# A change to a kernel

A Trainium2 kernel in Tile for eight cores. Each change is traced through the code before it is run; then its result is given, and at the end why.

## The inputs

From the reference program:

~~~python
kernel_name = 'mk_seq_postln_d1_jaxref_r4_2717a1'
~~~

The reference program's inputs, by name, type and shape, before any split over the cores:

~~~text
L0_attn_x: bfloat16 [16, 1024, 256]
L0_attn_Wq: bfloat16 [256, 256]
L0_attn_bq: bfloat16 [256]
L0_attn_Wk: bfloat16 [256, 256]
L0_attn_bk: bfloat16 [256]
L0_attn_Wv: bfloat16 [256, 256]
L0_attn_bv: bfloat16 [256]
L0_attn_Wo: bfloat16 [256, 256]
L0_attn_bo: bfloat16 [256]
L0_ffn_W1: bfloat16 [1024, 256]
L0_ffn_b1: bfloat16 [1024]
L0_ffn_W2: bfloat16 [256, 1024]
L0_ffn_b2: bfloat16 [256]
~~~

## The kernel

This version passes the check below.

~~~python
import math
import numpy as np
import ml_dtypes
import concourse.bass as bass
from concourse import mybir
BF = mybir.dt.bfloat16
F32 = mybir.dt.float32
AF = mybir.ActivationFunctionType
OP = mybir.AluOpType
AX = mybir.AxisListType
PSUM = bass.MemoryType.PSUM
B, S, D, H, HD, DFF = 2, 1024, 256, 16, 16, 1024
EPS_LN = 1e-5
EPS_Q = 1e-5
ALPHA = 1.3
VW = 32
def input_shard_spec():
    return {"L0_attn_x": (("core_a", "core_b", "hbm"), None, None)}
def _tables():
    inv = 1.0 / 10000.0 ** (np.arange(0, HD, 2, dtype=np.float32) / HD)
    fr = np.outer(np.arange(S, dtype=np.float32), inv.astype(np.float32))
    cos, sin = np.cos(fr), np.sin(fr)
    j = (np.arange(128) % HD) // 2
    sign = np.where(np.arange(128) % 2 == 0, -1.0, 1.0)
    ct = cos[:, j].T.astype(np.float32)
    st = (sin[:, j].T * sign[:, None]).astype(np.float32)
    tab = np.stack([ct.reshape(128, 2, 512), st.reshape(128, 2, 512)], axis=2)
    return np.ascontiguousarray(tab.reshape(128, 2048))
def _selectors():
    p = np.arange(128)
    r = p % 32
    sel = np.zeros((128, 8 + 256), np.float32)
    for par in range(2):
        own = (r // 16) == par
        slot = r == (16 if par == 0 else 0)
        sel[:, par * 4 + 0] = own
        sel[:, par * 4 + 1] = slot
        sel[:, par * 4 + 2] = ~slot
        for i in range(128):
            if own[i]:
                sel[i, 8 + par * 128 + (i // 32) * 32 + (16 if par == 0 else 0)] = -ALPHA / 256.0
    return sel
def kernel(tc, ins, outs):
    nc = tc.nc
    x_d = ins["L0_attn_x"]
    out_d = outs[0]
    bf = ml_dtypes.bfloat16
    idm_np = np.zeros((128, 256), np.float32)
    idm_np[:, 0:128] = np.eye(128)
    idm_np[np.arange(128) ^ 1, 128 + np.arange(128)] = 1.0
    idm_d = nc.inline_tensor(idm_np.astype(bf), name="c_idm")
    tab_d = nc.inline_tensor(_tables(), name="c_tab")
    sel_d = nc.inline_tensor(_selectors(), name="c_sel")
    import contextlib
    es = contextlib.ExitStack()
    with es:
        const = es.enter_context(tc.tile_pool(name="const", bufs=1))
        big = es.enter_context(tc.tile_pool(name="big", bufs=1))
        work = es.enter_context(tc.tile_pool(name="work", bufs=2))
        ptp = es.enter_context(tc.tile_pool(name="ptp", bufs=3))
        small = es.enter_context(tc.tile_pool(name="small", bufs=4))
        ps_s = es.enter_context(tc.tile_pool(name="ps_s", bufs=1, space=PSUM))
        ps_o = es.enter_context(tc.tile_pool(name="ps_o", bufs=1, space=PSUM))
        ps_m = es.enter_context(tc.tile_pool(name="ps_m", bufs=2, space=PSUM))
        idm = const.tile([128, 2, 128], BF, name="idm")
        nc.scalar.dma_start(out=idm[:], in_=idm_d[:, :].rearrange("p (r e) -> p r e", r=2))
        ident, swap = idm[:, 0, :], idm[:, 1, :]
        w_nat = {nm: work.tile([128, 2, D], BF, name=f"wn_{nm}", bufs=1) for nm in ("q", "k", "v", "o")}
        def load_w(eng, nm):
            eng.dma_start(out=w_nat[nm][:], in_=ins[f"L0_attn_W{nm}"][:, :].rearrange("(t p) d -> p t d", p=128))
        xs = [[big.tile([128, 4, D], BF, name=f"xs{b}{n}") for n in range(2)] for b in range(B)]
        def load_x(eng, b, n):
            eng.dma_start(out=xs[b][n][:], in_=x_d[b, n * 512:(n + 1) * 512, :].rearrange("(t p) d -> p t d", p=128))
        tab = [const.tile([128, 2, 512], F32, name=f"tab{n}") for n in range(2)]
        bcol = const.tile([128, 3, 2], BF, name="bcol")
        sel = const.tile([128, 8 + 256], F32, name="sel")
        load_w(nc.sync, "k")
        load_x(nc.sync, 0, 0)
        load_w(nc.scalar, "q")
        nc.scalar.dma_start(out=tab[0][:], in_=tab_d[:, 0:1024].rearrange("p (r s) -> p r s", r=2))
        for i, nm in ((0, "q"), (1, "k")):
            nc.gpsimd.dma_start(out=bcol[:, i, :], in_=ins[f"L0_attn_b{nm}"][:].rearrange("(m p) -> p m", p=128))
        load_x(nc.sync, 0, 1)
        nc.sync.dma_start(out=sel[:], in_=sel_d[:, :])
        nc.sync.dma_start(out=tab[1][:], in_=tab_d[:, 1024:2048].rearrange("p (r s) -> p r s", r=2))
        load_w(nc.sync, "v")
        load_w(nc.sync, "o")
        for n in range(2):
            load_x(nc.sync, 1, n)
        w1n = work.tile([128, 8, D], BF, name="w1n", bufs=1)
        nc.sync.dma_start(out=w1n[:], in_=ins["L0_ffn_W1"][:, :].rearrange("(t p) d -> p t d", p=128))
        w2n = work.tile([128, 2, DFF], BF, name="w2n", bufs=1)
        nc.sync.dma_start(out=w2n[:], in_=ins["L0_ffn_W2"][:, :].rearrange("(t p) f -> p t f", p=128))
        warm = const.tile([128, 1], F32, name="warm")
        nc.vector.memset(warm[:], 0.0)
        nc.scalar.activation(out=warm[:], in_=warm[:], func=AF.Exp)
        ones_row = const.tile([1, 128], BF, name="ones_row")
        nc.gpsimd.memset(ones_row[:], 1.0)
        ones_sq = const.tile([128, 128], F32, name="ones_sq")
        nc.gpsimd.memset(ones_sq[:], 1.0)
        mhalf = const.tile([128, 2], F32, name="mhalf")
        nc.gpsimd.memset(mhalf[:], -0.5)
        V, kT, qT, xT = [], [], [], []
        for b in range(B):
            v_ = [big.tile([128, 2, H, VW], BF, name=f"V{b}{t}") for t in range(4)]
            for t in v_:
                nc.gpsimd.memset(t[:, :, :, HD + 1:VW], 0.0)
                nc.gpsimd.memset(t[:, :, :, HD:HD + 1], 1.0)
            V.append(v_)
            kT.append([[big.tile([128, 512], BF, name=f"kT{b}{g}{n}") for n in range(2)] for g in range(4)])
            qT.append([[big.tile([128, 512], BF, name=f"qT{b}{g}{n}") for n in range(2)] for g in range(4)])
            xT.append([big.tile([128, 2, 512], BF, name=f"xT{b}{n}") for n in range(2)])
        nc.gpsimd.dma_start(out=bcol[:, 2, :], in_=ins["L0_attn_bv"][:].rearrange("(m p) -> p m", p=128))
        b1c = const.tile([128, 8], BF, name="b1c")
        nc.gpsimd.dma_start(out=b1c[:], in_=ins["L0_ffn_b1"][:].rearrange("(m p) -> p m", p=128))
        rows = const.tile([1, 2, D], BF, name="rows")
        nc.gpsimd.dma_start(out=rows[:, 0, :], in_=ins["L0_attn_bo"][:].rearrange("(o d) -> o d", o=1))
        nc.gpsimd.dma_start(out=rows[:, 1, :], in_=ins["L0_ffn_b2"][:].rearrange("(o d) -> o d", o=1))
        def msb():
            return ps_m.tile([128, 512], F32, name="ms")
        def msbf(shape):
            return ps_m.tile(shape, BF, name="ms")
        def pro():
            turn[0] ^= 1
            return ps_s.tile([128, 3 - turn[0], 512], F32, name=f"sc{turn[0]}")
        def probf():
            turn[0] ^= 1
            return ps_s.tile([128, 3 - turn[0], 1024], BF, name=f"sc{turn[0]}")
        turn = [1]
        wT = {}
        for nm in ("q", "k"):
            wT[nm] = [const.tile([128, 2, 2, 128], BF, name=f"wT_{nm}{m}") for m in range(2)]
        def prep_qk(nm, m, early=False):
            w = w_nat[nm]
            t = wT[nm][m]
            ps = probf()[:, 0, 0:512] if early else msbf([128, 512])[:]
            for r in range(2):
                for c in range(2):
                    o = (r * 2 + c) * 128
                    nc.tensor.transpose(ps[:, o:o + 128], w[:, m, c * 128:(c + 1) * 128], idm[:, r, :])
            dst = t[:].rearrange("p r c e -> p (r c e)")
            if early:
                nc.scalar.copy(out=dst, in_=ps)
            else:
                nc.vector.tensor_copy(out=dst, in_=ps)
        def prep_plain(nm, eng=None):
            w = w_nat[nm]
            t = const.tile([128, 2, D], BF, name=f"wT_{nm}")
            ps = msbf([128, 2, D])
            for c in range(2):
                for et in range(2):
                    nc.tensor.transpose(ps[:, c, et * 128:(et + 1) * 128], w[:, et, c * 128:(c + 1) * 128], ident)
            if eng is nc.scalar:
                nc.scalar.copy(out=t[:], in_=ps[:])
            else:
                nc.vector.tensor_copy(out=t[:], in_=ps[:])
            wT[nm] = t
        def xt_piece(b, n, early=False):
            ps = probf()[:, 0:2, 0:512] if early else msbf([128, 2, 512])[:]
            for c in range(2):
                for t in range(4):
                    nc.tensor.transpose(ps[:, c, t * 128:(t + 1) * 128], xs[b][n][:, t, c * 128:(c + 1) * 128], ident)
            if early:
                nc.scalar.copy(out=xT[b][n][:, 0, :], in_=ps[:, 0, :])
                nc.vector.tensor_copy(out=xT[b][n][:, 1, :], in_=ps[:, 1, :])
            else:
                nc.vector.tensor_copy(out=xT[b][n][:], in_=ps)
        bias2 = const.tile([128, 2, 2, 2], F32, name="bias2")
        def prep_bias():
            ps = msb()
            for r in range(2):
                nc.tensor.matmul(ps[:, r * 4:r * 4 + 4], idm[:, r, :], bcol[:, 0:2, :].rearrange("p i m -> p (i m)"), start=True, stop=True)
            nc.vector.tensor_copy(out=bias2[:].rearrange("p i r m -> p r i m"), in_=ps[:, 0:8].rearrange("p (r i m) -> p r i m", r=2, i=2))
        bo_bc = const.tile([128, D], F32, name="bo_bc")
        b2_bc = const.tile([128, D], F32, name="b2_bc")
        def prep_rows():
            bvb = const.tile([128, 2, 128], BF, name="bvb")
            for c in range(2):
                nc.gpsimd.tensor_copy(out=bvb[:, c, :], in_=bcol[:, 2, c:c + 1].to_broadcast([128, 128]))
            yield
            ps = msb()
            for c in range(2):
                nc.tensor.matmul(ps[:, 0:D], bvb[:, c, :], wT["o"][:, c, :], start=(c == 0), stop=False)
            nc.tensor.matmul(ps[:, 0:D], ones_row[:], rows[:, 0, :], start=False, stop=True)
            nc.vector.tensor_copy(out=bo_bc[:], in_=ps[:, 0:D])
            yield
            ps = msb()
            nc.tensor.matmul(ps[:, 0:D], ones_row[:], rows[:, 1, :], start=True, stop=True)
            nc.vector.tensor_copy(out=b2_bc[:], in_=ps[:, 0:D])
            yield
        comp = {}
        def proj(b, nm, m, n, early=False):
            i = 0 if nm == "q" else 1
            cp = work.tile([128, 512], BF, name=f"cp_{nm}{m}{n}", bufs=1)
            comp[(b, nm, m, n)] = cp
            ab = []
            big_ps = pro() if early else None
            for r in range(2):
                ps = big_ps[:, r, :] if early else msb()[:]
                for c in range(2):
                    nc.tensor.matmul(ps, wT[nm][m][:, r, c, :], xT[b][n][:, c, :], start=(c == 0), stop=(c == 1))
                t = work.tile([128, 512], F32, name=f"rope{r}")
                nc.vector.scalar_tensor_tensor(out=t[:], in0=ps, scalar=bias2[:, i, r, m:m + 1], in1=tab[n][:, r, :], op0=OP.add, op1=OP.mult)
                ab.append(t)
                if r == 0:
                    yield
            eng = nc.vector if early else nc.gpsimd
            eng.tensor_tensor(out=cp[:], in0=ab[0][:], in1=ab[1][:], op=OP.add)
            yield
        def k_split(b, m, par, n):
            nc.vector.tensor_scalar(out=kT[b][m * 2 + par][n][:], in0=comp[(b, "k", m, n)][:], scalar1=sel[:, par * 4:par * 4 + 1], scalar2=sel[:, par * 4 + 1:par * 4 + 2], op0=OP.mult, op1=OP.add)
        wsel = {}
        def wsel_piece(b, m):
            ks = small.tile([128, 1], F32, name="ks")
            nc.vector.tensor_reduce(out=ks[:], in_=comp[(b, "k", m, 0)][:, 0:256], axis=AX.X, op=OP.add, apply_absolute_value=True)
            w = work.tile([128, 2, 128], BF, name=f"wsel{m}", bufs=1)
            nc.vector.tensor_scalar(out=w[:].rearrange("p a e -> p (a e)"), in0=sel[:, 8:264], scalar1=ks[:], scalar2=None, op0=OP.mult)
            wsel[(b, m)] = w
        absq = {}
        def abs_piece(b, m, n):
            aq = work.tile([128, 512], BF, name=f"aq{m}", bufs=1)
            cq = comp[(b, "q", m, n)]
            nc.vector.scalar_tensor_tensor(out=aq[:], in0=cq[:], scalar=-1.0, in1=cq[:], op0=OP.mult, op1=OP.max)
            absq[(b, m, n)] = aq
        def q_split(b, m, par, n, early=False):
            ps = pro()[:, 0, :] if early else msb()[:]
            nc.tensor.matmul(ps, wsel[(b, m)][:, par, :], absq[(b, m, n)][:], start=True, stop=True)
            nc.vector.scalar_tensor_tensor(out=qT[b][m * 2 + par][n][:], in0=comp[(b, "q", m, n)][:], scalar=sel[:, par * 4 + 2:par * 4 + 3], in1=ps, op0=OP.mult, op1=OP.add)
        def v_piece(b, t2):
            ps = msb()
            for u in range(2):
                t = t2 * 2 + u
                for c in range(2):
                    nc.tensor.matmul(ps[:, u * D:(u + 1) * D], xT[b][t // 4][:, c, (t % 4) * 128:(t % 4 + 1) * 128], wT["v"][:, c, :], start=(c == 0), stop=(c == 1))
            nc.vector.tensor_copy(out=V[b][t2][:, :, :, 0:HD], in_=ps[:].rearrange("p (u h d) -> p u h d", u=2, d=HD))
        w1T = const.tile([128, 2, DFF], BF, name="w1T")
        w2T = const.tile([128, 8, D], BF, name="w2T")
        qw = {}
        def quant(src, n, nm):
            s = small.tile([128, 2], F32, name="gs")
            flat = src[:].rearrange("p a b -> p (a b)")
            for hf in range(2):
                nc.vector.tensor_reduce(out=s[:, hf:hf + 1], in_=flat[:, hf * 1024:(hf + 1) * 1024], axis=AX.X, op=OP.add, apply_absolute_value=True)
                yield
            ps = msb()
            nc.tensor.matmul(ps[:, 0:2], ones_sq[:], s[:], start=True, stop=True)
            th = const.tile([128, 4], F32, name=f"th_{nm}")
            nc.vector.tensor_reduce(out=th[:, 2:3], in_=ps[:, 0:2], axis=AX.X, op=OP.add)
            nc.vector.tensor_scalar(out=th[:, 0:1], in0=th[:, 2:3], scalar1=0.5 / n, scalar2=0.5 * EPS_Q, op0=OP.mult, op1=OP.add)
            nc.vector.tensor_scalar(out=th[:, 1:2], in0=th[:, 0:1], scalar1=-1.0, scalar2=None, op0=OP.mult)
            yield
            neg = work.tile([128, 2048], BF, name="qneg", bufs=1)
            q = work.tile(list(src.shape), BF, name=f"qw_{nm}", bufs=1)
            qf = q[:].rearrange("p a b -> p (a b)")
            nc.vector.tensor_scalar(out=neg[:], in0=flat, scalar1=th[:, 1:2], scalar2=None, op0=OP.is_lt)
            yield
            nc.vector.tensor_scalar(out=qf, in0=flat, scalar1=th[:, 0:1], scalar2=None, op0=OP.is_gt)
            yield
            nc.gpsimd.tensor_tensor(out=qf, in0=qf, in1=neg[:], op=OP.subtract)
            yield
            qw[nm] = q
        def late_prep():
            prep_plain("o")
            yield
            yield from prep_rows()
            yield from quant(w1n, 1024.0 * 256.0, "w1")
            yield from quant(w2n, 1024.0 * 256.0, "w2")
            for c in range(2):
                ps = msbf([128, DFF])
                for t in range(8):
                    nc.tensor.transpose(ps[:, t * 128:(t + 1) * 128], qw["w1"][:, t, c * 128:(c + 1) * 128], ident)
                nc.vector.tensor_copy(out=w1T[:, c, :], in_=ps[:])
                yield
            for hf in range(2):
                ps = msbf([128, 4, D])
                for f in range(4):
                    for dt_ in range(2):
                        ft = hf * 4 + f
                        nc.tensor.transpose(ps[:, f, dt_ * 128:(dt_ + 1) * 128], qw["w2"][:, dt_, ft * 128:(ft + 1) * 128], ident)
                nc.vector.tensor_copy(out=w2T[:, hf * 4:(hf + 1) * 4, :], in_=ps[:])
                yield
        units = [(b, qc, g, kt, j) for b in range(B) for qc in range(2) for g in range(4) for kt in range(8) for j in range(4)]
        steps = []
        while sum(map(len, steps)) < len(units):
            at = sum(map(len, steps))
            steps.append(units[at:at + (2 if len(steps) % 2 else 3)])
        nsteps = len(steps)
        per = nsteps // 4
        rden = const.tile([128, 16, 16], F32, name="rden")
        o_t, pts, acc = {}, {}, {}
        def scores(i):
            us = steps[i]
            W = 3 - i % 2
            ps = ps_s.tile([128, W, 512], F32, name=f"sc{i % 2}")
            for a, (b, qc, g, kt, j) in enumerate(us):
                r = slice(32 * j, 32 * j + 32)
                nc.tensor.matmul(ps[:, a, :], kT[b][g][kt // 4][r, (kt % 4) * 128:(kt % 4 + 1) * 128], qT[b][g][qc][r, :], start=True, stop=True)
            pt = ptp.tile([128, W, 512], BF, name=f"pt{i % 2}")
            nc.scalar.activation(out=pt[:, 0:len(us), :], in_=ps[:, 0:len(us), :], func=AF.Exp, scale=0.25)
            for a, u in enumerate(us):
                pts[u] = pt[:, a, :]
        def pv(u):
            b, qc, g, kt, j = u
            pt = pts.pop(u)
            first = kt == 0 and j == 0
            if first:
                acc[(b, qc, g)] = (ps_o.tile([128, 4, 4, VW], F32, name="acc"), [])
            a, st = acc[(b, qc, g)]
            h = (g // 2) * 8 + 2 * j + g % 2
            for qt in range(4):
                is_st = first and qt == 0
                ins_ = nc.tensor.matmul(
                    a[:, qt, j, :], pt[:, qt * 128:(qt + 1) * 128], V[b][kt // 2][:, kt % 2, h, :],
                    start=is_st, stop=(kt == 7 and j == 3 and qt == 3), skip_group_check=True)
                if is_st:
                    st.append(ins_)
                elif kt == 0:
                    tc.add_manual_dep(ins_.ins, st[0].ins.name, mybir.DependencyInfo(mybir.DependencyClass.NoSync, mybir.DependencyReason.DATA), reason="bank start")
            if kt == 7 and j == 3:
                if g == 0:
                    o_t[(b, qc)] = work.tile([128, 4, D], BF, name="o_t")
                o = o_t[(b, qc)]
                r = rden[:, (b * 2 + qc) * 4 + g, :].rearrange("p (a c) -> p a c", a=4)
                nc.vector.reciprocal(out=r, in_=a[:, :, :, HD])
                ov = o[:].rearrange("p q (m j e d) -> p q m j e d", m=2, j=4, e=2)[:, :, g // 2, :, g % 2, :]
                nc.vector.tensor_tensor(out=ov, in0=a[:, :, :, 0:HD], in1=r.unsqueeze(3).to_broadcast([128, 4, 4, HD]), op=OP.mult)
        def rstd_of(mv):
            r = small.tile([128, 2], F32, name="rstd")
            nc.gpsimd.tensor_scalar(out=r[:], in0=mv[:, :, 1], scalar1=EPS_LN, scalar2=None, op0=OP.add)
            nc.gpsimd.tensor_tensor(out=r[:], in0=r[:], in1=mhalf[:], op=OP.pow)
            return r
        def tail(b, qc):
            o = o_t[(b, qc)]
            x_ = xs[b][qc]
            xb = work.tile([128, 4, D], F32, name="xb", bufs=1)
            for qt in range(4):
                nc.gpsimd.tensor_tensor(out=xb[:, qt, :], in0=x_[:, qt, :], in1=bo_bc[:], op=OP.add)
            ps = msbf([128, 2, 512])
            for qt in range(4):
                for c in range(2):
                    nc.tensor.transpose(ps[:, c, qt * 128:(qt + 1) * 128], o[:, qt, c * 128:(c + 1) * 128], ident)
            oT = work.tile([128, 2, 512], BF, name="oT")
            nc.vector.tensor_copy(out=oT[:], in_=ps[:])
            yield
            x1 = work.tile([128, 4, D], BF, name="x1")
            xr = work.tile([128, 4, D], F32, name="xb", bufs=1)
            pend = []
            def norm(pair, t, mv, r, dst):
                for u in range(2):
                    nc.vector.tensor_scalar(out=dst[:, pair * 2 + u, :], in0=t[:, u, :], scalar1=mv[:, u, 0:1], scalar2=r[:, u:u + 1], op0=OP.subtract, op1=OP.mult)
            def stats(ps, res, pair):
                t = work.tile([128, 2, D], F32, name="t1")
                nc.vector.tensor_tensor(out=t[:], in0=ps[:].rearrange("p (u d) -> p u d", u=2), in1=res[:, pair * 2:pair * 2 + 2, :], op=OP.add)
                mv = small.tile([128, 2, 2], F32, name="mv")
                for u in range(2):
                    bs = small.tile([128, 6], F32, name="bs")
                    nc.vector.bn_stats(out=bs[:], in_=t[:, u, :])
                    nc.vector.bn_aggr(out=mv[:, u, :], in_=bs[:])
                return t, mv, rstd_of(mv)
            for pair in range(2):
                ps = msb()
                for u in range(2):
                    qt = pair * 2 + u
                    for c in range(2):
                        nc.tensor.matmul(ps[:, u * D:(u + 1) * D], oT[:, c, qt * 128:(qt + 1) * 128], wT["o"][:, c, :], start=(c == 0), stop=(c == 1))
                pend.append((pair,) + stats(ps, xb, pair))
                yield
            for pair in range(2):
                pr_, t, mv, r = pend[pair]
                norm(pair, t, mv, r, x1)
                for u in range(2):
                    qt = pair * 2 + u
                    nc.gpsimd.tensor_tensor(out=xr[:, qt, :], in0=x1[:, qt, :], in1=b2_bc[:], op=OP.add)
                yield
            ps = msbf([128, 2, 512])
            for qt in range(4):
                for c in range(2):
                    nc.tensor.transpose(ps[:, c, qt * 128:(qt + 1) * 128], x1[:, qt, c * 128:(c + 1) * 128], ident)
            x1T = work.tile([128, 2, 512], BF, name="x1T")
            nc.vector.tensor_copy(out=x1T[:], in_=ps[:])
            yield
            hT = work.tile([128, 8, 512], BF, name="hT", bufs=1)
            for f in range(8):
                ps = msb()
                for c in range(2):
                    nc.tensor.matmul(ps[:], w1T[:, c, f * 128:(f + 1) * 128], x1T[:, c, :], start=(c == 0), stop=(c == 1))
                nc.vector.tensor_scalar(out=hT[:, f, :], in0=ps[:], scalar1=b1c[:, f:f + 1], scalar2=0.0, op0=OP.add, op1=OP.max)
                yield
            ob = work.tile([128, 4, D], BF, name="ob")
            pend = []
            for pair in range(2):
                ps = msb()
                n = 0
                for u in range(2):
                    qt = pair * 2 + u
                    for f in range(8):
                        nc.tensor.matmul(ps[:, u * D:(u + 1) * D], hT[:, f, qt * 128:(qt + 1) * 128], w2T[:, f, :], start=(f == 0), stop=(f == 7))
                        n += 1
                        if n % 4 == 0 and n < 16:
                            yield
                pend.append((pair,) + stats(ps, xr, pair))
                yield
            for pair in range(2):
                pr_, t, mv, r = pend[pair]
                norm(pair, t, mv, r, ob)
            send(b, qc, ob)
            yield
        outv = out_d[:, :, :].rearrange("(r b) (c t p) d -> b c p r t d", b=2, c=2, p=128)
        def send(b, qc, ob):
            ev = work.tile([128, 8, 4, D], BF, name="ev", bufs=1)
            with tc.collective(replica_groups=[list(range(8))], shared_outs=[ev[:]], sems=1) as cc:
                (recv,) = cc.sems
                cc.remote_dma_broadcast_einops(ev[:].rearrange("p r t d -> p r (t d)"), ob[:].rearrange("p t d -> p (t d)"), remote_sem=recv, repeat="R p f -> S p R f")
                cc.wait_inc(recv, 16, acquire=[ev[:]])
            for r in range(8):
                (nc.sync if r % 2 else nc.scalar if (b, qc) == (1, 1) else nc.sync).dma_start(out=outv[b, qc][:, r], in_=ev[:, r, :, :])
        def drain(gen):
            for _ in gen:
                pass
        es.enter_context(tc.manual_schedule(engines={mybir.EngineType.PE, mybir.EngineType.Activation, mybir.EngineType.DVE}))
        prep_qk("k", 0, early=True)
        prep_bias()
        prep_qk("q", 0, early=True)
        xt_piece(0, 0, early=True)
        drain(proj(0, "k", 0, 0, early=True))
        drain(proj(0, "q", 0, 0, early=True))
        k_split(0, 0, 0, 0)
        wsel_piece(0, 0)
        abs_piece(0, 0, 0)
        q_split(0, 0, 0, 0, early=True)
        xt_piece(0, 1, early=True)
        prep_plain("v", nc.scalar)
        drain(proj(0, "k", 0, 1, early=True))
        k_split(0, 0, 0, 1)
        v_piece(0, 0)
        def rest0():
            b = 0
            v_piece(b, 1)
            yield
            k_split(b, 0, 1, 0)
            k_split(b, 0, 1, 1)
            v_piece(b, 2)
            yield
            q_split(b, 0, 1, 0)
            yield
            v_piece(b, 3)
            yield
            prep_qk("k", 1)
            yield
            yield from proj(b, "k", 1, 0)
            prep_qk("q", 1)
            wsel_piece(b, 1)
            yield
            yield from proj(b, "q", 1, 0)
            abs_piece(b, 1, 0)
            yield from proj(b, "k", 1, 1)
            q_split(b, 1, 0, 0)
            for n in range(2):
                k_split(b, 1, 0, n)
            yield
            q_split(b, 1, 1, 0)
            for n in range(2):
                k_split(b, 1, 1, n)
            yield
            for m in range(2):
                yield from proj(b, "q", m, 1)
                abs_piece(b, m, 1)
                for par in range(2):
                    q_split(b, m, par, 1)
                    yield
        def batch(b):
            for n in range(2):
                xt_piece(b, n)
                yield
            for m in range(2):
                yield from proj(b, "k", m, 0)
                wsel_piece(b, m)
                yield from proj(b, "k", m, 1)
                for n in range(2):
                    yield from proj(b, "q", m, n)
                    abs_piece(b, m, n)
                    k_split(b, m, 0, n)
                    k_split(b, m, 1, n)
                    for par in range(2):
                        q_split(b, m, par, n)
                        yield
                    if m == 0:
                        for t2 in range(2):
                            v_piece(b, n * 2 + t2)
                            yield
        fills = [(0, lambda: rest0()), (0, lambda: late_prep()), (0, lambda: batch(1)),
                 (per + 2, lambda: tail(0, 0)), (2 * per + 2, lambda: tail(0, 1)), (3 * per + 2, lambda: tail(1, 0))]
        cur = [None]
        def fill(i):
            while True:
                if cur[0] is None:
                    if not fills or fills[0][0] > i:
                        return
                    cur[0] = fills.pop(0)[1]()
                try:
                    next(cur[0])
                    return
                except StopIteration:
                    cur[0] = None
        held = []
        scores(0)
        for i in range(nsteps):
            if i + 1 < nsteps:
                scores(i + 1)
            if i > 0:
                us = held + steps[i - 1]
                held = []
                for n, u in enumerate(us):
                    if u[3] == 0 and u[4] == 0 and n > 0:
                        held = us[n:]
                        break
                    pv(u)
            fill(i)
        for u in held + steps[-1]:
            pv(u)
        print("LEFT", len(fills), cur[0] is not None)
        while cur[0] is not None or fills:
            fill(10 ** 6)
        drain(tail(1, 1))
~~~

## The check

Each version is built for the chip and then run in the instruction-level simulator with its race detector on. The run must end, and the outputs must be finite and agree with the reference within bounds. A version can fail by a data race, a semaphore race, a deadlock, NaN or inf, wrong values, a read of memory that it has not written, or a refusal by the build. The simulator fills memory that was never written with NaN and refuses most reads of bytes that still belong to an earlier tile. Tile gives a tile its slot at its first write; tiles of one tag take their slots in the order in which the code first writes them, while other ready work may be reordered; a deadlock over slots is found when the kernel is built.

## Change 1, to the kernel above

~~~diff
--- before.py
+++ after.py
@@ -91,6 +91,8 @@
         nc.sync.dma_start(out=w1n[:], in_=ins["L0_ffn_W1"][:, :].rearrange("(t p) d -> p t d", p=128))
         w2n = work.tile([128, 2, DFF], BF, name="w2n", bufs=1)
         nc.sync.dma_start(out=w2n[:], in_=ins["L0_ffn_W2"][:, :].rearrange("(t p) f -> p t f", p=128))
+        zeros = work.tile([128, 512], BF, name="rope0")
+        nc.vector.memset(zeros[:], 0.0)
         warm = const.tile([128, 1], F32, name="warm")
         nc.vector.memset(warm[:], 0.0)
         nc.scalar.activation(out=warm[:], in_=warm[:], func=AF.Exp)
@@ -127,6 +129,10 @@
             turn[0] ^= 1
             return ps_s.tile([128, 3 - turn[0], 1024], BF, name=f"sc{turn[0]}")
         turn = [1]
+        def heat(n):
+            ps = ps_o.tile([128, 512], F32, name="acc")
+            for _ in range(n):
+                nc.tensor.matmul(ps[:], zeros[:, 0:128], zeros[:], start=True, stop=True)
         wT = {}
         for nm in ("q", "k"):
             wT[nm] = [const.tile([128, 2, 2, 128], BF, name=f"wT_{nm}{m}") for m in range(2)]
@@ -177,36 +183,36 @@
             bvb = const.tile([128, 2, 128], BF, name="bvb")
             for c in range(2):
                 nc.gpsimd.tensor_copy(out=bvb[:, c, :], in_=bcol[:, 2, c:c + 1].to_broadcast([128, 128]))
-            yield
+            yield 2
             ps = msb()
             for c in range(2):
                 nc.tensor.matmul(ps[:, 0:D], bvb[:, c, :], wT["o"][:, c, :], start=(c == 0), stop=False)
             nc.tensor.matmul(ps[:, 0:D], ones_row[:], rows[:, 0, :], start=False, stop=True)
             nc.vector.tensor_copy(out=bo_bc[:], in_=ps[:, 0:D])
-            yield
+            yield 1
             ps = msb()
             nc.tensor.matmul(ps[:, 0:D], ones_row[:], rows[:, 1, :], start=True, stop=True)
             nc.vector.tensor_copy(out=b2_bc[:], in_=ps[:, 0:D])
-            yield
+            yield 1
         comp = {}
         def proj(b, nm, m, n, early=False):
             i = 0 if nm == "q" else 1
             cp = work.tile([128, 512], BF, name=f"cp_{nm}{m}{n}", bufs=1)
             comp[(b, nm, m, n)] = cp
             ab = []
-            big_ps = pro() if early else None
+            big_ps = pro() if early is True else None
             for r in range(2):
-                ps = big_ps[:, r, :] if early else msb()[:]
+                ps = big_ps[:, r, :] if early is True else msb()[:]
                 for c in range(2):
                     nc.tensor.matmul(ps, wT[nm][m][:, r, c, :], xT[b][n][:, c, :], start=(c == 0), stop=(c == 1))
                 t = work.tile([128, 512], F32, name=f"rope{r}")
                 nc.vector.scalar_tensor_tensor(out=t[:], in0=ps, scalar=bias2[:, i, r, m:m + 1], in1=tab[n][:, r, :], op0=OP.add, op1=OP.mult)
                 ab.append(t)
                 if r == 0:
-                    yield
+                    yield 1
             eng = nc.vector if early else nc.gpsimd
             eng.tensor_tensor(out=cp[:], in0=ab[0][:], in1=ab[1][:], op=OP.add)
-            yield
+            yield 1
         def k_split(b, m, par, n):
             nc.vector.tensor_scalar(out=kT[b][m * 2 + par][n][:], in0=comp[(b, "k", m, n)][:], scalar1=sel[:, par * 4:par * 4 + 1], scalar2=sel[:, par * 4 + 1:par * 4 + 2], op0=OP.mult, op1=OP.add)
         wsel = {}
@@ -241,27 +247,27 @@
             flat = src[:].rearrange("p a b -> p (a b)")
             for hf in range(2):
                 nc.vector.tensor_reduce(out=s[:, hf:hf + 1], in_=flat[:, hf * 1024:(hf + 1) * 1024], axis=AX.X, op=OP.add, apply_absolute_value=True)
-                yield
+                yield 1
             ps = msb()
             nc.tensor.matmul(ps[:, 0:2], ones_sq[:], s[:], start=True, stop=True)
             th = const.tile([128, 4], F32, name=f"th_{nm}")
             nc.vector.tensor_reduce(out=th[:, 2:3], in_=ps[:, 0:2], axis=AX.X, op=OP.add)
             nc.vector.tensor_scalar(out=th[:, 0:1], in0=th[:, 2:3], scalar1=0.5 / n, scalar2=0.5 * EPS_Q, op0=OP.mult, op1=OP.add)
             nc.vector.tensor_scalar(out=th[:, 1:2], in0=th[:, 0:1], scalar1=-1.0, scalar2=None, op0=OP.mult)
-            yield
+            yield 1
             neg = work.tile([128, 2048], BF, name="qneg", bufs=1)
             q = work.tile(list(src.shape), BF, name=f"qw_{nm}", bufs=1)
             qf = q[:].rearrange("p a b -> p (a b)")
             nc.vector.tensor_scalar(out=neg[:], in0=flat, scalar1=th[:, 1:2], scalar2=None, op0=OP.is_lt)
-            yield
+            yield 1
             nc.vector.tensor_scalar(out=qf, in0=flat, scalar1=th[:, 0:1], scalar2=None, op0=OP.is_gt)
-            yield
+            yield 1
             nc.gpsimd.tensor_tensor(out=qf, in0=qf, in1=neg[:], op=OP.subtract)
-            yield
+            yield 1
             qw[nm] = q
         def late_prep():
             prep_plain("o")
-            yield
+            yield 1
             yield from prep_rows()
             yield from quant(w1n, 1024.0 * 256.0, "w1")
             yield from quant(w2n, 1024.0 * 256.0, "w2")
@@ -270,7 +276,7 @@
                 for t in range(8):
                     nc.tensor.transpose(ps[:, t * 128:(t + 1) * 128], qw["w1"][:, t, c * 128:(c + 1) * 128], ident)
                 nc.vector.tensor_copy(out=w1T[:, c, :], in_=ps[:])
-                yield
+                yield 1
             for hf in range(2):
                 ps = msbf([128, 4, D])
                 for f in range(4):
@@ -278,7 +284,7 @@
                         ft = hf * 4 + f
                         nc.tensor.transpose(ps[:, f, dt_ * 128:(dt_ + 1) * 128], qw["w2"][:, dt_, ft * 128:(ft + 1) * 128], ident)
                 nc.vector.tensor_copy(out=w2T[:, hf * 4:(hf + 1) * 4, :], in_=ps[:])
-                yield
+                yield 1
         units = [(b, qc, g, kt, j) for b in range(B) for qc in range(2) for g in range(4) for kt in range(8) for j in range(4)]
         steps = []
         while sum(map(len, steps)) < len(units):
@@ -341,7 +347,7 @@
                     nc.tensor.transpose(ps[:, c, qt * 128:(qt + 1) * 128], o[:, qt, c * 128:(c + 1) * 128], ident)
             oT = work.tile([128, 2, 512], BF, name="oT")
             nc.vector.tensor_copy(out=oT[:], in_=ps[:])
-            yield
+            yield 2
             x1 = work.tile([128, 4, D], BF, name="x1")
             xr = work.tile([128, 4, D], F32, name="xb", bufs=1)
             pend = []
@@ -364,28 +370,28 @@
                     for c in range(2):
                         nc.tensor.matmul(ps[:, u * D:(u + 1) * D], oT[:, c, qt * 128:(qt + 1) * 128], wT["o"][:, c, :], start=(c == 0), stop=(c == 1))
                 pend.append((pair,) + stats(ps, xb, pair))
-                yield
+                yield 1 + pair
             for pair in range(2):
                 pr_, t, mv, r = pend[pair]
                 norm(pair, t, mv, r, x1)
                 for u in range(2):
                     qt = pair * 2 + u
                     nc.gpsimd.tensor_tensor(out=xr[:, qt, :], in0=x1[:, qt, :], in1=b2_bc[:], op=OP.add)
-                yield
+                yield 1 + pair
             ps = msbf([128, 2, 512])
             for qt in range(4):
                 for c in range(2):
                     nc.tensor.transpose(ps[:, c, qt * 128:(qt + 1) * 128], x1[:, qt, c * 128:(c + 1) * 128], ident)
             x1T = work.tile([128, 2, 512], BF, name="x1T")
             nc.vector.tensor_copy(out=x1T[:], in_=ps[:])
-            yield
+            yield 2
             hT = work.tile([128, 8, 512], BF, name="hT", bufs=1)
             for f in range(8):
                 ps = msb()
                 for c in range(2):
                     nc.tensor.matmul(ps[:], w1T[:, c, f * 128:(f + 1) * 128], x1T[:, c, :], start=(c == 0), stop=(c == 1))
                 nc.vector.tensor_scalar(out=hT[:, f, :], in0=ps[:], scalar1=b1c[:, f:f + 1], scalar2=0.0, op0=OP.add, op1=OP.max)
-                yield
+                yield 1 + f // 7
             ob = work.tile([128, 4, D], BF, name="ob")
             pend = []
             for pair in range(2):
@@ -397,14 +403,14 @@
                         nc.tensor.matmul(ps[:, u * D:(u + 1) * D], hT[:, f, qt * 128:(qt + 1) * 128], w2T[:, f, :], start=(f == 0), stop=(f == 7))
                         n += 1
                         if n % 4 == 0 and n < 16:
-                            yield
+                            yield 1
                 pend.append((pair,) + stats(ps, xr, pair))
-                yield
+                yield 1 + pair
             for pair in range(2):
                 pr_, t, mv, r = pend[pair]
                 norm(pair, t, mv, r, ob)
             send(b, qc, ob)
-            yield
+            yield 1
         outv = out_d[:, :, :].rearrange("(r b) (c t p) d -> b c p r t d", b=2, c=2, p=128)
         def send(b, qc, ob):
             ev = work.tile([128, 8, 4, D], BF, name="ev", bufs=1)
@@ -418,90 +424,114 @@
             for _ in gen:
                 pass
         es.enter_context(tc.manual_schedule(engines={mybir.EngineType.PE, mybir.EngineType.Activation, mybir.EngineType.DVE}))
+        heat(10)
         prep_qk("k", 0, early=True)
+        prep_qk("q", 0, early=True)
+        heat(3)
+        xt_piece(0, 0, early=True)
         prep_bias()
-        prep_qk("q", 0, early=True)
-        xt_piece(0, 0, early=True)
         drain(proj(0, "k", 0, 0, early=True))
         drain(proj(0, "q", 0, 0, early=True))
         k_split(0, 0, 0, 0)
         wsel_piece(0, 0)
         abs_piece(0, 0, 0)
         q_split(0, 0, 0, 0, early=True)
-        xt_piece(0, 1, early=True)
-        prep_plain("v", nc.scalar)
-        drain(proj(0, "k", 0, 1, early=True))
-        k_split(0, 0, 0, 1)
-        v_piece(0, 0)
         def rest0():
             b = 0
+            prep_plain("v", nc.vector)
+            xt_piece(b, 1)
+            yield 0
+            v_piece(b, 0)
+            yield 1
+            yield from proj(b, "k", 0, 1, early=2)
             v_piece(b, 1)
-            yield
+            yield 1
+            k_split(b, 0, 0, 1)
+            v_piece(b, 2)
+            yield 1
+            q_split(b, 0, 1, 0)
             k_split(b, 0, 1, 0)
             k_split(b, 0, 1, 1)
-            v_piece(b, 2)
-            yield
-            q_split(b, 0, 1, 0)
-            yield
+            yield 1
             v_piece(b, 3)
-            yield
+            yield 1
             prep_qk("k", 1)
-            yield
+            yield 1
+            prep_qk("q", 1)
+            yield 1
             yield from proj(b, "k", 1, 0)
-            prep_qk("q", 1)
+            yield from proj(b, "q", 1, 0)
             wsel_piece(b, 1)
-            yield
-            yield from proj(b, "q", 1, 0)
+            yield from proj(b, "k", 1, 1)
             abs_piece(b, 1, 0)
-            yield from proj(b, "k", 1, 1)
+            k_split(b, 1, 0, 0)
+            k_split(b, 1, 1, 0)
+            yield 2
             q_split(b, 1, 0, 0)
-            for n in range(2):
-                k_split(b, 1, 0, n)
-            yield
+            yield 1
             q_split(b, 1, 1, 0)
-            for n in range(2):
-                k_split(b, 1, 1, n)
-            yield
-            for m in range(2):
-                yield from proj(b, "q", m, 1)
-                abs_piece(b, m, 1)
-                for par in range(2):
-                    q_split(b, m, par, 1)
-                    yield
+            k_split(b, 1, 0, 1)
+            k_split(b, 1, 1, 1)
+            yield 1
+            yield from proj(b, "q", 0, 1)
+            yield from proj(b, "q", 1, 1)
+            abs_piece(b, 0, 1)
+            yield 1
+            q_split(b, 0, 0, 1)
+            abs_piece(b, 1, 1)
+            yield 1
+            q_split(b, 0, 1, 1)
+            yield 1
+            q_split(b, 1, 0, 1)
+            yield 1
+            q_split(b, 1, 1, 1)
+            yield 1
         def batch(b):
             for n in range(2):
                 xt_piece(b, n)
-                yield
+                yield 2
             for m in range(2):
                 yield from proj(b, "k", m, 0)
+                yield from proj(b, "k", m, 1)
                 wsel_piece(b, m)
-                yield from proj(b, "k", m, 1)
+                yield from proj(b, "q", m, 0)
+                k_split(b, m, 0, 0)
+                k_split(b, m, 1, 0)
+                yield from proj(b, "q", m, 1)
+                k_split(b, m, 0, 1)
+                k_split(b, m, 1, 1)
+                abs_piece(b, m, 0)
+                if m == 0:
+                    for t2 in range(2):
+                        v_piece(b, t2)
+                        yield 1
+                abs_piece(b, m, 1)
+                if m == 0:
+                    for t2 in range(2):
+                        v_piece(b, t2 + 2)
+                        yield 1
+                else:
+                    yield 2
                 for n in range(2):
-                    yield from proj(b, "q", m, n)
-                    abs_piece(b, m, n)
-                    k_split(b, m, 0, n)
-                    k_split(b, m, 1, n)
                     for par in range(2):
                         q_split(b, m, par, n)
-                        yield
-                    if m == 0:
-                        for t2 in range(2):
-                            v_piece(b, n * 2 + t2)
-                            yield
-        fills = [(0, lambda: rest0()), (0, lambda: late_prep()), (0, lambda: batch(1)),
-                 (per + 2, lambda: tail(0, 0)), (2 * per + 2, lambda: tail(0, 1)), (3 * per + 2, lambda: tail(1, 0))]
-        cur = [None]
+                        yield 1
+        todo = [(0, rest0), (0, late_prep), (0, lambda: batch(1)),
+                (per + 2, lambda: tail(0, 0)), (2 * per + 2, lambda: tail(0, 1)), (3 * per + 2, lambda: tail(1, 0))]
+        active = []
         def fill(i):
-            while True:
-                if cur[0] is None:
-                    if not fills or fills[0][0] > i:
-                        return
-                    cur[0] = fills.pop(0)[1]()
+            while len(active) < 2 and todo and todo[0][0] <= i:
+                active.append([todo.pop(0)[1](), 0])
+            for ent in list(active):
+                if ent[1] > i:
+                    continue
                 try:
-                    next(cur[0])
+                    ent[1] = i + next(ent[0])
+                    if ent[1] == i:
+                        ent[1] = i + next(ent[0])
                     return
                 except StopIteration:
-                    cur[0] = None
+                    active.remove(ent)
         held = []
         scores(0)
         for i in range(nsteps):
@@ -518,7 +548,8 @@
             fill(i)
         for u in held + steps[-1]:
             pv(u)
-        print("LEFT", len(fills), cur[0] is not None)
-        while cur[0] is not None or fills:
-            fill(10 ** 6)
+        i = nsteps
+        while todo or active:
+            fill(i)
+            i += 1
         drain(tail(1, 1))
~~~

### Trace

1. Inventory of the diff, in order.
   - `zeros`: a [128,512] BF tile of `work` under tag `rope0`, with a vector memset.
   - `heat(n)`: PE writes into `ps_o` tag `acc` (one bank, bufs=1).
   - `prep_rows`, `proj`, `quant`, `late_prep`, `tail`: each yield now carries a number. `proj` tests `early is True` for its PSUM choice.
   - Prologue: two heats, `prep_bias` moved later, and the n=1 work and V moved into `rest0`.
   - `rest0` and `batch` reordered: tags `cp_*`, `wsel{m}`, `aq{m}`, `ms`.
   - `fill`: two active generators, each with a next-ready step.
   - Closing loop: `i` counts up from `nsteps`.

2. `zeros` under `rope0`. The tag has the pool's bufs=2, and its other tiles are 2048 bytes per partition, so 1024 bytes fit. Is it overwritten before `heat` reads it? `heat(3)` is the last reader. The first `rope0` of `proj(0,"k",0,0)` takes the other slot, and the second, in `proj(0,"q",0,0)`, waits only for PE matmuls already issued. No later code names `zeros`, so this is safe.

3. `heat` and `acc`. [128,512] F32 is 2 KiB, the same bank as `[128, 4, 4, VW]`. The second heat waits for the first's matmuls, which come earlier on PE. Do the bits that heat sets corrupt `pv`? The first `pv` matmul has `start=is_st`, and the Trainium skill's PSUM page states that such a matmul clears the whole 2 KiB bank over the quadrants it writes. M is 128 here, so all four quadrants are cleared. Operands are BF in SBUF and N=512. Nothing is wrong here.

4. Early PSUM turn. `turn` starts at 1, giving k prep sc0, q prep sc1, xt sc0, proj k sc1, proj q sc0, q_split sc1. Then `scores(0)` takes sc0, whose previous tile is read by DVE before `k_split`. `bias2` is written by `prep_bias` before the first `proj`. `early=2` takes `msb()` and the vector add. All legal.

5. Does every yield carry an int? `prep_rows` has three, `proj` two, `quant` five, `late_prep` three sites besides its delegations, `tail` eight. All are numbered, so `i + next(...)` never meets None.

6. Producers against readers for b=0. Step 2k begins at unit 5k. `fill(0)` runs `prep_plain("v")` and `xt_piece(0,1)`, meets `yield 0`, sets ent[1]=0 and advances again: `v_piece(b, 0)`. `pv` of step 0 is at i=1, so V[0][0] exists.
   Fills 1 and 2 do proj k01, fill 3 `v_piece(b,1)`, fill 4 `k_split(b,0,0,1)` and `v_piece(b,2)`. Unit 16 (kt=4) is in step 6, whose scores are issued at i=5, after fill 4. V[0][1] is first read at i=4, after fill 3. V[0][3] is written at fill 6 and read from i=10.
   For g=1, unit 32 is in step 12, issued at i=11; its k and q splits are at fill 5. For g=2, unit 64 is in step 25, issued at i=24; its splits are at fills 15, 17 and 18. For qc=1, unit 128 is issued at i=50 and the last q_split is at fill 27. No read precedes its writer.

7. Tag `aq{m}` (`work.tile([128, 512], BF, name=f"aq{m}", bufs=1)`) in `rest0`. `abs_piece(0,0,0)` is in the prologue; its readers are the prologue q_split and the one at fill 5; `abs_piece(b,0,1)` is at fill 23. For aq1, readers are at fills 17 and 18, and the rewrite is at fill 24. One slot suffices.

8. When does `batch(1)` run? `rest0` ends at fill 28. At 29 `batch` does `xt_piece(1,0)` in the gap left by `yield 2`. `late_prep` then holds priority until it ends at 48, where `batch` does its second xt. `proj` k00 is at 50–51, k01 at 52–53, q00 at 54–55, q01 at 56–57.
   At fill 58: k_splits, `abs_piece(b, m, 0)`, `v_piece(b,0)`. At 59: `v_piece(b,1)`. At 60: `abs_piece(b, m, 1)`, `v_piece(b,2)`. At 61: `v_piece(b,3)`. At 62–65: the q_splits, n=0 first.

9. Is the aq0 slot free at fill 60? The tile of `absq[(1,0,0)]` is still to be read by the matmuls `absq[(b, m, n)][:]` of `q_split(1,0,0,0)` and `q_split(1,0,1,0)` at fills 62 and 63. The tile of (1,0,1) is a second tile of the same tag with bufs=1. Its first write is the DVE `scalar_tensor_tensor` at fill 60, so that write waits for two PE matmuls traced later.

10. Can PE reach those matmuls while DVE waits? DVE is in `manual_schedule(engines={PE, Activation, DVE})`, which is read here as keeping traced order. Everything on DVE after the fill-60 abs is held, including the `tensor_copy` of `v_piece(1,2)` and of `v_piece(1,3)`.
   On PE the next `ms` tiles are v2, v3, then the q_split's `msb()`. `ps_m` has bufs=2. v2 and v3 fill both slots, and each is freed only by a DVE copy behind the blocked abs. The first matmul of `q_split(1,0,0,0)` needs a third `ms` slot, so it waits on DVE.
   The cycle is: DVE abs(1,0,1) → release of aq0 → PE q_split matmul → `ms` slot → DVE copy of v2 → behind abs(1,0,1).

11. Could another order break it? Scores use `sc*` and Activation only, so they free no `ms` slot. `pv` also puts reciprocals on DVE, adding more work behind the block. The v pieces come before q_split in traced order, so `ms` tiles are first written v2, v3, q_split. The removed `batch` had q_split for each `n` directly after its abs, so the single aq slot was free; the new order breaks that.

12. m=1 for comparison. Fill 74 writes `abs_piece(b,1,0)` and then `abs_piece(b,1,1)` with no v pieces between. Two `ms` slots are enough for both par matmuls of n=0, so that pair alone might clear. It is not needed for the verdict.

13. Tail overlap. `nsteps`=205 and `per`=51, so tails open at 53, 104 and 155. tail(0,0) first steps at 75, resumes at 80 when `batch` ends, and its last stats on `xr` fall at 104. tail(0,1) writes `xb` at 105, after that read. The bufs=1 tag `xb` therefore does not tangle for this pair.

14. Weighing. Heat, V order, splits and tail 0/1 overlap all close. The aq0 slot in `batch(1)` with m=0 is held by a tile whose readers sit behind the DVE instruction that wants the slot, through the two `ms` slots. It does not depend on timing once DVE and PE keep traced order. The forecast is a deadlock over slots, found while building.

Verdict before the run: it deadlocks (chance of passing: 4 in 100).

### Result

The version deadlocked.

~~~text
concourse.bass_interp.DeadlockException: Deadlock detected!
Tile aq0_1606 (needed by I-1607, InstTensorScalarPtr from kernel.py::229) is waiting for a slot of tag 'aq0' (without tag= or offset=, a tile's tag is its name) of pool 'work' (bufs=1); all of that tag's slots are held by aq0_1561.
Tile ms_1651 (needed by I-1652, InstMatmult from kernel.py::233) is waiting for a slot of tag 'ms' (without tag= or offset=, a tile's tag is its name) of pool 'ps_m' (bufs=2); all of that tag's slots are held by ms_1608, ms_1632.
If the tiles on a line above must be live at the same time, raise bufs= for their tag or give some of them another tag.
Core 0, ins I-1613, InstTensorCopy from kernel.py::241 deadlocked waiting for instruction I-1607, InstTensorScalarPtr from kernel.py::229 to start in instruction I-1613
Core 0, ins I-1637, InstTensorCopy from kernel.py::241 deadlocked waiting for instruction I-1613, InstTensorCopy from kernel.py::241 to start in instruction I-1637
Core 0, ins I-1653, InstTensorScalarPtr from kernel.py::234 deadlocked waiting for instruction I-1652, InstMatmult from kernel.py::233 to complete in instruction I-1653
Core 0, ins I-1653, InstTensorScalarPtr from kernel.py::234 deadlocked waiting for instruction I-1637, InstTensorCopy from kernel.py::241 to start in instruction I-1653
Core 0, ins I-1655, InstMatmult from kernel.py::303 deadlocked waiting for instruction I-1652, InstMatmult from kernel.py::233 to start in instruction I-1655
Core 0, ins I-1656, InstMatmult from kernel.py::303 deadlocked waiting for instruction I-1655, InstMatmult from kernel.py::303 to start in instruction I-1656
Core 0, ins I-1657, InstMatmult from kernel.py::303 deadlocked waiting for instruction I-1655, InstMatmult from kernel.py::303 to start in instruction I-1657
Core 0, ins I-1659, InstActivation from kernel.py::305 deadlocked waiting for instruction I-1655, InstMatmult from kernel.py::303 to complete in instruction I-1659
[cut]
~~~

## Trying a fix

Steps 9 and 10 found it: aq0_1606, needed by I-1607, waits for aq0_1561; ms_1651, needed by I-1652, waits behind ms_1608 and ms_1632. Batch needs two live aq tiles per m, so bufs=2 supplies the slot and keeps the new order; aq1 in step 12 shares this line.

~~~diff
--- before.py
+++ after.py
@@ -225,5 +225,5 @@
         absq = {}
         def abs_piece(b, m, n):
-            aq = work.tile([128, 512], BF, name=f"aq{m}", bufs=1)
+            aq = work.tile([128, 512], BF, name=f"aq{m}", bufs=2)
             cq = comp[(b, "q", m, n)]
             nc.vector.scalar_tensor_tensor(out=aq[:], in0=cq[:], scalar=-1.0, in1=cq[:], op0=OP.mult, op1=OP.max)
~~~

The write for (1,0,1) then waits only for readers of (0,0,1), traced at fills 25 and 26. For m=1 the second abs no longer waits for matmuls queued behind tail(0,0) and its `ms` tile. The two tags grow by 2 KiB per partition in all, to about 206 KiB against roughly 208 KiB usable, which is the main risk. Tail overlap could still hide a second fault, though its slot order closes on recount. Chance of passing: 88 in 100.

The patched version passed the check.

The patched version passed, and was not run on a chip. It cures the fault: each m has two aq slots, at 2 KiB more per partition in all, with the new order kept. The m=1 pair was not run alone, so a fault there is not proven. The forecast's "traced at fills 25 and 26" is false: the readers of (0,0,1) are the q_splits at fills 24 and 25. The feared space and overlap faults did not appear.

## Why change 1 failed

The deciding rule, from the message and the code, is that a slot returns only after the last access to its tile, here a read, and that PE and DVE keep traced order under `manual_schedule`.

In the passing kernel the same single-slot line was protected because `batch` issued both q_splits of one n before the next abs.

On a chip. The build stops while the instructions are being ordered, so no program exists and nothing reaches a chip.

The trace in hindsight. The forecast was right and its cause is the reported one; steps 9 and 10 decided it. The message settles step 10's reading that DVE keeps traced order: I-1613 waits for I-1607 to start.

Step 12 is false: "Two `ms` slots are enough for both par matmuls of n=0". Tail(0,0) first steps at fill 75, as step 13 has it, between the abs pair at 74 and the two n=0 q_splits at 76 and 77. Its `msbf` tile, copied by DVE behind `abs_piece(b,1,1)`, takes one slot, so the second par matmul lacks one: likely the same cycle for m=1, not run alone. The second `aq` slot in the patched version removes it too.

Step 11 is false in "directly after its abs": two `k_split` calls, which use no `ms`, stood between.

To carry over. When a change batches several producers ahead of their consumers, check every tag they share that has fewer slots than tiles then live: if the first write of a later tile comes before the last reader of the tile whose slot it needs, count the other slots, here `ms`, which work queued behind that write must free for that reader.
